# A change to a kernel

A Trainium2 kernel in raw Bass. Each change is traced through the code before it is run; then its result is given, and at the end why.

## The inputs

From the reference program:

~~~python
kernel_name = 'mk_decoder_preln_d1_seqx_r2_945b1c'
~~~

The reference program's inputs, by name, type and shape:

~~~text
x: float32 [4, 1024, 512]
ctx_1024: float32 [4, 64, 512]
mask_Bx1xSxS2_ik1: int32 [4, 1, 1024, 64]
L0_attn_W_qkv: float32 [512, 1536]
L0_attn_W_out: float32 [512, 512]
L0_attn_b_out: float32 [512]
L0_xattn_Wq: float32 [512, 512]
L0_xattn_bq: float32 [512]
L0_xattn_Wk: float32 [512, 512]
L0_xattn_bk: float32 [512]
L0_xattn_Wv: float32 [512, 512]
L0_xattn_bv: float32 [512]
L0_xattn_Wo: float32 [512, 512]
L0_ffn_w1: float32 [512, 2048]
L0_ffn_b1: float32 [2048]
L0_ffn_w2: float32 [2048, 512]
L0_ffn_b2: float32 [512]
~~~

## The kernel

This version passes the check below. Parts that the changes do not touch are left out, as marked.

~~~python
import concourse.bass as bass
from concourse import mybir
from contextlib import ExitStack
P = 128
BATCH, SEQ, E = 4, 1024, 512
EC = E // P
TILE = 512
NB = TILE // P
TILES = BATCH * SEQ // TILE
TILES_PER_BATCH = SEQ // TILE
KEYS = 64
HEADS, HEAD_DIM = 16, 32
PAIRS = HEADS // 2
# ... lines 14 to 18 left out
SELF_SCALE = float(E) ** -0.5
CROSS_SCALE = float(HEAD_DIM) ** -0.5
MASKED = -3.0e38
WARM_UP = 8
# ... lines 23 to 38 stand in the diff
FIRST_BANK = (0, 1, 5, 3)
def decoder_layer_program(nc, x, ctxT, mask, wqkvT, woutT, b_out, xwqT, bq, xwkT, bk, xwvT, bv, xwoT,
                          w1, b1, w2, b2, out):
    fp32, fp32r, i32 = mybir.dt.float32, mybir.dt.float32r, mybir.dt.int32
    ALU, ACT, AX = mybir.AluOpType, mybir.ActivationFunctionType, mybir.AxisListType
    def product(pe, out_ap, lhs, rhs, start, stop):
        pe.matmul(out_ap, lhs[1], rhs[0], start=start, stop=False)
        pe.matmul(out_ap, lhs[0], rhs[1], start=False, stop=False)
        return pe.matmul(out_ap, lhs[0], rhs[0], start=False, stop=stop)
    def f(ap):
        return ap.bitcast(fp32)
    def cols(n, width=P):
        return slice(n * width, (n + 1) * width)
# ... lines 52 to 57 left out
    with whole:
        def names(stack):
            def sb(name, shape, dt=fp32):
                return stack.enter_context(nc.sbuf_tensor(name, shape, dt))
            def pair(name, shape):
                return sb(name + "_hi", shape, fp32r), sb(name + "_lo", shape, fp32r)
            def sem(name):
                return stack.enter_context(nc.semaphore(name))
            return sb, pair, sem
        def at(hl, *index):
            return tuple(part[(slice(None),) + index] for part in hl)
        sb, pair, sem = names(whole)
        bank = [whole.enter_context(nc.psum_tensor(f"bank{i}", [P, TILE], fp32)) for i in range(8)]
        ident = sb("ident", [P, P])
        resid = sb("resid", [P, 2, NB, E])
        zn = sb("zn", [P, NB, E])
        zT_parts = sb("zT", [P, 2, EC, TILE], fp32r)
        zT = zT_parts[:, 0, :, :], zT_parts[:, 1, :, :]
        raws = sb("raws", [P, 2 * STAGES, E])
# ... lines 77 to 80 left out
        mv1, mv2, mv3 = sb("mv1", [P, NB, 2]), sb("mv2", [P, NB, 2]), sb("mv3", [P, NB, 2])
        ve1, ve2, ve3 = sb("ve1", [P, NB]), sb("ve2", [P, NB]), sb("ve3", [P, NB])
        rstd1, rstd2, rstd3 = sb("rstd1", [P, NB]), sb("rstd2", [P, NB]), sb("rstd3", [P, NB])
# ... lines 84 to 93 left out
        ln1, ln2, ln3 = (tuple(sem(f"{n}_{what}") for what in ("stats", "mv", "ve", "rstd", "ready"))
                         for n in ("ln1", "ln2", "ln3"))
        z1_ready, z2_ready, z3_ready = ln1[4], ln2[4], ln3[4]
        z1T_done, z1T_hi, z1T_lo = sem("z1T_done"), sem("z1T_hi"), sem("z1T_lo")
        z2T_done, z2T_hi, z2T_lo = sem("z2T_done"), sem("z2T_hi"), sem("z2T_lo")
# ... lines 99 to 101 left out
        proj_done, x2_ready = sem("proj_done"), sem("x2_ready")
        def chunks(ap):
            return ap.rearrange("p (c t) -> p c t", c=EC)
# ... lines 105 to 117 left out
        def norm_rows(dve, rows_of, mv, rstd, ln, t):
            dve.wait_ge(ln[3], t + 1)
            for i in range(NB):
                dve.tensor_scalar(zn[:, i, :], rows_of(i), mv[:, i, 0:1], rstd[:, i:i + 1],
                                  ALU.subtract, ALU.mult).then_inc(ln[4], 1)
        def transposed_rows(pe, ready, t, i, to_bank, done):
            pe.wait_ge(ready, NB * t + i + 1)
            for c in range(EC):
                last = pe.transpose(bank[to_bank][:, cols(c)], zn[:, i, cols(c)], ident[:, :])
            last.then_inc(done, 1)
        def transpose_high(act, i, from_bank, done, made, t):
            act.wait_ge(done, NB * t + i + 1)
            act.activation(zT[0][:, :, cols(i)], chunks(bank[from_bank][:, :]), ACT.Copy).then_inc(made, 1)
# ... lines 131 to 134 left out
        def transposed_chunks(pe, t, first_bank):
            pe.wait_ge(z1_ready, NB * (t + 1))
            for c in range(EC):
                for i in range(NB):
                    last = pe.transpose(bank[first_bank + c][:, cols(i)], zn[:, i, cols(c)], ident[:, :])
# ... lines 140 to 163 left out
        def second_residual(dve, b, i, slot, banks=PROJ_BANK):
            dve.wait_ge(proj_done, NB * b + i + 1)
            dve.tensor_tensor(resid[:, slot, i, :], bank[banks[i]][:, :], resid[:, slot, i, :], ALU.add
                              ).then_inc(x2_ready, 1)
        QUADS = P // SQUARE
# ... lines 169 to 175 left out
        with layer:
            sb, pair, sem = names(layer)
# ... lines 178 to 180 left out
            wqk = weight_views(0)
# ... lines 182 to 189 left out
            attn = pair("attn", [P, 4, TILE])
# ... lines 191 to 196 left out
            values_done, values_added = sem("values_done"), sem("values_added")
            bias_loaded = sem("bias_loaded")
            z1_cols = sb("z1_cols", [P, EC, TILE])
            values = [z1_cols[:, b, :] for b in range(BATCH)]
            ahead = [raws[:, i, :] for i in range(NB)]
            turned = raws[:, 0:NB, :].rearrange("p n e -> p (n e)").rearrange(
                "p (c q i t) -> p (c q) i t", c=EC, q=QUADS, i=NB)
# ... lines 204 to 209 stand in the diff
                return part_[:, c, :].rearrange("p (i r t) -> p i r t", r=QUADS, i=NB)
            RAWS = 2 * NB
            def raw(n):
# ... lines 213 to 218 left out
            def stats_ahead(dve, n, blocks):
                for i in blocks:
                    dve.wait_ge(ahead_loaded[i], 16 * n)
                dve.nop(nofuse=True)
                for i in blocks:
                    dve.bn_stats(stats1[:, i, :], ahead[i]).then_inc(ln1[0], 1)
            def aggregate(dve, n, mv, ln):
                dve.wait_ge(ln1[0], NB * (n + 1))
                dve.nop(nofuse=True)
                for i in range(NB):
                    dve.bn_aggr(mv[:, i, :], stats1[:, i, :]).then_inc(ln[1], 1)
# ... lines 230 to 236 left out
            with setup:
                sb, pair, sem = names(setup)
                PARTS = 8
# ... lines 240 to 257 left out
                with nc.Block() as block:
# ... lines 259 to 357 left out
                    def _(pe):
                        def fold(first_chunk, banks, done):
                            for c in range(EC):
# ... lines 361 to 366 left out
                                for m in range(EC):
                                    pe.matmul(bank[banks + m][:, :], part[1][:, n % PARTS, cols(m)],
                                              part[0][:, (n + 1) % PARTS, :], start=False, stop=False)
                                    last = pe.matmul(bank[banks + m][:, :], part[0][:, n % PARTS, cols(m)],
# ... lines 371 to 391 left out
                        for b in range(BATCH):
                            for c in range(EC // 2, EC):
                                last = value_share(b, c)
                            last.then_inc(values_done, 1)
            both = ExitStack()
# ... lines 397 to 410 stand in the diff
                mask_loaded, mask_ready = sem("mask_loaded"), sem("mask_ready")
                y_done, s1_done, v_done, pT_done, pv_done = (
                    sem("y_done"), sem("s1_done"), sem("v_done"), sem("pT_done"), sem("pv_done"))
                q_done, s2_done, o_done = sem("q_done"), sem("s2_done"), sem("o_done")
                y_hi, v_hi, pT_hi, q_hi, o_hi = sem("y_hi"), sem("v_hi"), sem("pT_hi"), sem("q_hi"), sem("o_hi")
                y_lo, v_lo, pT_lo, q_lo, o_lo = sem("y_lo"), sem("v_lo"), sem("pT_lo"), sem("q_lo"), sem("o_lo")
# ... lines 417 to 419 left out
                s2_masked, attn_full, attn_lo = sem("s2_masked"), sem("attn_full"), sem("attn_lo")
                keys_done, keys_out, keys_stored = sem("keys_done"), sem("keys_out"), sem("keys_stored")
                kv_loaded, kv_hi, kv_ready = sem("kv_loaded"), sem("kv_hi"), sem("kv_ready")
                x_biased, x1_ready = sem("x_biased"), sem("x1_ready")
# ... lines 424 to 443 left out
                def pipeline(engine, step, last_step, peeled=0):
                    step(0, None, 0)
                    step(1, 0, 1)
                    with engine.Fori(0, (TILES - 2 - peeled) // 2) as n:
                        for u in range(2):
                            step(2 * n + u + 2, 2 * n + u + 1, u)
                    for t in range(TILES - peeled, TILES):
                        step(t, t - 1, t % 2)
                    last_step(TILES - 1)
# ... lines 453 to 459 stand in the diff
                    return not (isinstance(a, int) and a >= TILES - 2)
                with nc.Block() as block:
                    @block.sync
                    def _(sp):
# ... lines 464 to 474 left out
                        for b in range(BATCH):
                            sp.wait_ge(values_added, b + 1)
                            sp.dma_start(values_dram[b, :, :], values[b]).then_inc(values_stored, 16)
                        sp.dma_start(b2_row[:, :], b2.partition_broadcast(P)).then_inc(b_loaded, 16)
                        def step(a, b, par):
                            if b is not None:
                                sp.wait_ge(kv_ready, len(BLOCKS) * (b + 1))
                                load_kv(b + 1)
                            if more(a):
                                sp.wait_ge(z1_turned, NB * (a + 1))
# ... lines 485 to 499 stand in the diff
                            if b is not None:
                                sp.wait_ge(s2_masked, PAIRS * (b + 1))
                                load_mask(b + 1)
                            if b is None:
                                sp.wait_ge(keys_out, EC)
                                sp.dma_start(keys_dram.rearrange("b p n -> p b n"),
                                             keysT.rearrange("p b c k -> p b (c k)")).then_inc(keys_stored, 16)
                            if isinstance(a, int) and a == TILES - 1:
                                for i in range(NB):
                                    sp.wait_ge(x1_ready, NB * a + i + 1)
                                    sp.dma_start(x_in[:, i, :], x2_dram[i, :, :]).then_inc(x_loaded[i], 16)
                            else:
# ... lines 512 to 529 stand in the diff
                    @block.gpsimd
                    def _(pool):
                        def silu_low(b, j):
                            pool.wait_ge(attn_full, PAIRS * b + j + 1)
                            pool.tensor_tensor(attn[1][:, j % 4, :], act_in[:, j % 3, :], f(attn[0][:, j % 4, :]),
                                               ALU.subtract).then_inc(attn_lo, 1)
                        def step(a, b, par):
# ... lines 537 to 542 left out
                            else:
                                pool.wait_ge(z2_ready, NB * a)
# ... lines 545 to 559 left out
                        def last_step(b):
# ... lines 561 to 565 left out
                    def _(act):
                        def y_high(a, m):
                            act.wait_ge(y_done, EC * a + m + 1)
                            act.activation(yv[0][:, m, :], bank[y_bank(a, m)][:, :], ACT.Copy).then_inc(y_hi, 1)
# ... lines 570 to 580 left out
                        def keys_high(b):
                            act.wait_ge(kv_loaded, 32 * (b + 1))
                            for hi, source in SECOND + [(hi, source) for (hi, _), source in BLOCKS]:
                                act.activation(hi, source, ACT.Copy).then_inc(kv_hi, 1)
                        def q_high(b, m):
                            act.wait_ge(q_done, EC * b + m + 1)
# ... lines 587 to 589 left out
                        def z1_high_now(a):
                            act.wait_ge(z1_moved, MOVES * a)
                            act.wait_ge(v_done, NB * a)
                            for c in range(EC):
                                z1_high(c)
                        def z1_high(c):
                            act.activation(by_blocks(zT[0], c), by_quads(c), ACT.Copy).then_inc(z1T_hi, 1)
                        def step(a, b, par):
                            if b is not None:
# ... lines 599 to 616 stand in the diff
                            act.wait_ge(s1_bias, a + 1)
                            for i in range(NB):
                                act.activation(prob[:, i, :], prob[:, i, :], ACT.Exp, bias=nbias[:, i:i + 1],
# ... lines 620 to 631 left out
                            act.activation(probT[0][:, :], bank[PROB_BANK][:, :], ACT.Copy).then_inc(pT_hi, 1)
                            if b is not None:
# ... lines 634 to 636 left out
                                silu(b, 7)
                                o_high(b, 2)
# ... lines 639 to 662 stand in the diff
                                q_high(b, m)
                            silu(b, 0)
# ... lines 665 to 679 left out
                            w1_high(act, 0)
                            w1_high(act, 1)
                            o_high(b, 2, LAST_OUT_BANK)
                            o_high(b, 3, LAST_OUT_BANK)
                            transpose_high(act, 3, FIRST_BANK[3], z3T_done, z3T_hi, 0)
                        pipeline(act, step, last_step)
                    @block.vector
                    def _(dve):
                        def low(hl, m, from_bank, hi_made, made, value):
                            dve.wait_ge(hi_made, value)
                            dve.tensor_tensor(hl[1][:, m, :], bank[from_bank][:, :], f(hl[0][:, m, :]),
                                              ALU.subtract).then_inc(made, 1)
                        def v_low(a, i):
                            low(yv, i, VALUE_BANK[i], v_hi, v_lo, NB * a + i + 1)
                        def y_low(a, m):
                            low(yv, m, y_bank(a, m), y_hi, y_lo, EC * a + m + 1)
                        def add_values():
                            dve.wait_ge(bias_loaded, 64)
                            for b in range(BATCH):
                                dve.wait_ge(values_done, b + 1)
                                dve.tensor_tensor(values[b], bank[b][:, :], bv_row[:, :], ALU.add
                                                  ).then_inc(values_added, 1)
                        def o_low(b, m, banks=OUT_BANK):
                            low(qo, m, banks[m], o_hi, o_lo, EC * b + m + 1)
                        def q_low(b, m):
                            for n, r in enumerate(HALVES):
                                dve.wait_ge(q_hi, 2 * (EC * b + m) + n + 1)
                                dve.scalar_tensor_tensor(qo[n][HALVES[1 - n], m, :], bank[m][r, :],
                                                         bq_col[r, m:m + 1], f(qo[n][r, m, :]), ALU.add,
                                                         ALU.subtract).then_inc(q_lo, 1)
                        def mask_scores(b, j, banks=SCORE_BANK):
                            dve.wait_ge(s2_done, PAIRS * b + j + 1)
                            if j >= 3:
                                dve.wait_ge(attn_lo, PAIRS * b + j - 2)
                            dve.scalar_tensor_tensor(act_in[:, j % 3, :], bank[banks[j]][:, :], CROSS_SCALE,
                                                     mask_f[:, :], ALU.mult, ALU.mult).then_inc(s2_masked, 1)
                        def x1_rows(i, par):
                            return resid[:, par, i, :]
                        def start_step(b):
                            dve.wait_ge(kv_hi, len(SECOND + BLOCKS) * b + len(SECOND) + HEADS_PER_CHUNK)
                            for (hi, lo), source in BLOCKS[:HEADS_PER_CHUNK]:
                                dve.tensor_tensor(lo, source, f(hi), ALU.subtract).then_inc(kv_ready, 1)
                        def z1_low(a, c):
                            dve.wait_ge(z1T_hi, EC * a + c + 1)
# ... lines 724 to 734 stand in the diff
                                    dve.transpose(turned[:, :, i, :], zn[:, i, :].rearrange(
                                        "p (b f) -> p b f", f=SQUARE)).then_inc(z1_turned, 1)
# ... lines 737 to 740 left out
                        def values_low(b):
                            dve.wait_ge(kv_hi, len(SECOND + BLOCKS) * (b + 1))
                            for (hi, lo), source in BLOCKS[HEADS_PER_CHUNK:]:
                                dve.tensor_tensor(lo, source, f(hi), ALU.subtract).then_inc(kv_ready, 1)
                        def step(a, b, par):
                            if b is not None:
# ... lines 747 to 750 left out
                                if more(a) and not first(b):
                                    rows_ahead(a + 1, b)
                                q_low(b, 0)
                                q_low(b, 1)
                                if not first(b):
# ... lines 756 to 768 stand in the diff
                                if first(b):
                                    values_low(b)
                                turn(a, range(2))
                                mask_scores(b, 3)
                            else:
                                add_values()
# ... lines 775 to 794 stand in the diff
                                dve.tensor_tensor(prob[:, i, :], self_scores(i, 0), causal[:, :], ALU.add
                                                  ).then_inc(s1_large, 1)
                            for i in range(NB):
                                dve.wait_ge(s1_large, NB * a + i + 1)
                                dve.tensor_tensor(prob[:, i, :], self_scores(i, 1), prob[:, i, :], ALU.add
                                                  ).then_inc(s1_masked, 1)
                            dve.wait_ge(s1_masked, NB * (a + 1))
                            dve.reduce_max(nmax[:, :], prob[:, :, :], AX.X, negate=True).then_inc(s1_max, 1)
# ... lines 803 to 832 left out
                            for i in range(NB):
                                dve.wait_ge(pv_done, NB * a + i + 1)
                                if b is not None and not first(b):
# ... lines 836 to 844 stand in the diff
                                if b is not None and i in (1, 2):
                                    o_low(b, i + 1)
                                dve.bn_stats(stats[:, i, :], x1_rows(i, par)).then_inc(ln2[0], 1)
                            dve.wait_ge(ln2[0], NB * (a + 1))
# ... lines 849 to 886 stand in the diff
                            q_low(b, 1)
                            mask_now(b)
# ... lines 889 to 911 left out
                    def _(pe):
                        def project(to_bank, lhs, rhs, done):
                            for c in range(EC):
                                last = product(pe, bank[to_bank][:, :], lhs(c), rhs(c), c == 0, c == EC - 1)
                            last.then_inc(done, 1)
                        def y_rows(a, m):
                            project(y_bank(a, m), lambda c: at(wqk, c, cols(m)), lambda c: at(zT, c), y_done)
                        def value_rows(i):
                            project(VALUE_BANK[i], lambda c: at(zT, c, cols(i)), lambda c: at(wvo, c), v_done)
                        def cross_scores(m, banks=SCORE_BANK):
                            for n in range(2):
# ... lines 923 to 925 left out
                                pe.matmul(bank[banks[j]][:, :], kb_hi[:, j, :], qo[n][:, m, :],
                                          start=False, stop=True).then_inc(s2_done, 1)
                        def cross_output(b, m, banks=OUT_BANK):
                            pe.wait_ge(attn_lo, PAIRS * b + 2 * m + 2)
                            for n in range(2):
                                j = 2 * m + n
# ... lines 932 to 938 stand in the diff
                                last.then_inc(proj_done, 1)
# ... lines 940 to 984 stand in the diff
                                              zT_parts[:, :, c, cols(i)], start=c == 0, stop=False)
                                    last = pe.matmul(self_scores(i, 1), yv[1][:, c, cols(i)],
                                                     zT[0][:, c, cols(i)], start=False, stop=c == EC - 1)
                                if i % 2 == 1:
                                    last.then_inc(s1_done, 1)
                            if b is not None:
                                pe.wait_ge(s2_masked, PAIRS * b + 3)
                            value_rows(1)
                            if b is not None:
                                pe.wait_ge(kv_ready, len(BLOCKS) * (b + 1))
                                pe.wait_ge(s2_masked, PAIRS * b + 4)
# ... lines 996 to 1004 left out
                            for i in range(NB):
                                last = pe.transpose(bank[PROB_BANK][:, cols(i)], prob[:, i, :], ident[:, :])
                            last.then_inc(pT_done, 1)
                            if b is not None:
                                for i in (2, 3):
# ... lines 1010 to 1016 stand in the diff
                                pe.wait_ge(s2_masked, PAIRS * (b + 1))
                            for i in range(NB):
                                pe.wait_ge(v_lo, NB * a + max(i, 1) + 1)
                                product(pe, bank[BLOCK_BANK[i]][:, :], at(probT, cols(i)), at(yv, i), True, True
                                        ).then_inc(pv_done, 1)
                            if b is not None:
                                cross_output(b, 2)
# ... lines 1024 to 1034 stand in the diff
                                        last = product(pe, key_chunk(m), at(wk, c, cols(m)),
# ... lines 1036 to 1055 stand in the diff
                            pe.wait_ge(q_lo, 2 * (EC * b + 1))
                            cross_scores(0, LAST_SCORE_BANK)
                            queries(b, [3])
                            pe.wait_ge(x2_ready, NB * b)
                            pe.wait_ge(q_lo, 2 * (EC * b + 2))
# ... lines 1061 to 1063 left out
                            pe.wait_ge(q_lo, 2 * (EC * b + 3))
                            pe.wait_ge(s2_masked, PAIRS * b + 2)
# ... lines 1066 to 1068 left out
                            pe.wait_ge(q_lo, 2 * (EC * b + 4))
# ... lines 1070 to 1072 left out
                            pe.wait_ge(s2_masked, PAIRS * b + 6)
# ... lines 1074 to 1078 left out
                            pe.wait_ge(s2_masked, PAIRS * (b + 1))
                            pe.wait_ge(o_lo, EC * b + 2)
                            for i in range(NB):
                                output_share(i, 1, LAST_PROJ_BANK)
                            cross_output(b, 2, LAST_OUT_BANK)
                            cross_output(b, 3, LAST_OUT_BANK)
                            transposed_rows(pe, z3_ready, 0, 3, FIRST_BANK[3], z3T_done)
                            for c in (2, 3):
                                pe.wait_ge(o_lo, EC * b + c + 1)
                                for i in range(NB):
                                    output_share(i, c, LAST_PROJ_BANK)
                        pipeline(pe, step, last_step)
        feed = ExitStack()
        with feed:
            sb, pair, sem = names(feed)
            w2p = pair("w2p", [P, FC, E])
            hid = pair("hid", [P, 4, TILE])
            gelu_out = sb("gelu_out", [P, 2, TILE])
            z3_cols = sb("z3_cols", [P, EC, TILE])
# ... lines 1098 to 1113 left out
            with nc.Block() as block:
                @block.sync
                def _(sp):
                    def step(t, more, par):
# ... lines 1118 to 1146 left out
                def _(pool):
# ... lines 1148 to 1162 left out
                    def step(t, more, par):
# ... lines 1164 to 1298 left out
~~~

## The check

Each version is built for the chip and then run in the instruction-level simulator with its race detector on. The run must end, and the outputs must be finite and agree with the reference within bounds. A version can fail by a data race, a semaphore race, a deadlock, NaN or inf, wrong values, a read of memory that it has not written, or a refusal by the build. The simulator fills memory that was never written with NaN and refuses most reads of bytes that still belong to an earlier tile.

## Change 1, to the kernel above

~~~diff
--- before.py
+++ after.py
@@ -23,16 +23,17 @@
 STAGES = 3
 SQUARE = 32
 LINE = 128
-VALUE_BANK = (5, 6, 7, 0)
+VALUE_BANK = (0, 6, 7, 5)
 SELF_BANK = (4, 3)
-PROB_BANK = 5
+PROB_BANK = 0
 KEY_BANK = (7, 5)
 SCORE_BANK = (4, 5, 6, 7, 1, 2, 3, 4)
-OUT_BANK = (7, 0, 1, 5)
+OUT_BANK = (7, 5, 1, 0)
 BLOCK_BANK = (2, 3, 4, 6)
-FIRST_Z2_BANK = (4, 6, 7, 5)
-FIRST_Y_BANK = (4, 1, 2, 3)
-PROJ_BANK = (7, 0, 1, 5)
+Y_BANK = (2, 3, 4, 6)
+FIRST_Y_BANK = (4, 6, 5, 7)
+PROJ_BANK = (7, 5, 1, 0)
+END_PROJ_BANK = (7, 0, 1, 5)
 LAST_SCORE_BANK = (6, 7, 4, 5, 2, 6, 3, 4)
 LAST_OUT_BANK = (7, 6, 4, 6)
 LAST_PROJ_BANK = (0, 1, 2, 7)
@@ -204,6 +205,16 @@
             ahead_loaded, z1_turned = [sem(f"ahead_loaded{i}") for i in range(NB)], sem("z1_turned")
             z1_moved = sem("z1_moved")
             MOVES = 16 * QUADS * QUADS
+            z2_turned, z2_moved = sem("z2_turned"), sem("z2_moved")
+            def move_squares(engine, source, rows, moved):
+                for r in rows:
+                    for q in range(QUADS):
+                        engine.dma_start(
+                            z1_cols[cols(q, SQUARE), :, :].rearrange(
+                                "f c (r n) -> f c r n", r=QUADS)[:, :, r, :],
+                            source[cols(r, SQUARE), 0:NB, :].rearrange(
+                                "f c (q n) -> f c q n", q=QUADS)[:, :, q, :]
+                            ).then_inc(moved, 16)
             def by_quads(c):
                 return z1_cols[:, c, :].rearrange("p (r i t) -> p i r t", r=QUADS, i=NB)
             def by_blocks(part_, c):
@@ -397,14 +408,17 @@
             with both:
                 sb, pair, sem = names(both)
                 yv = pair("yv", [P, EC, TILE])
+                scratch = sb("scratch", [P, NB, E])
+                turned2 = scratch[:, :, :].rearrange("p n e -> p (n e)").rearrange(
+                    "p (c q i t) -> p (c q) i t", c=EC, q=QUADS, i=NB)
                 HALVES = cols(0, P // 2), cols(1, P // 2)
-                act_in = sb("act_in", [P, 3, TILE])
-                keysT = act_in[:, 0:2, :].rearrange("p s (b c k) -> p (s b) c k", b=BATCH // 2, c=EC)
+                act_in = scratch[:, 0:3, :]
+                keysT = raws[:, NB:NB + 2, :].rearrange("p s (b c k) -> p (s b) c k", b=BATCH // 2, c=EC)
                 mask_i = sb("mask_i", [P, TILE], i32)
                 mask_f = f(mask_i[:, :])
                 keys_now = sb("keys_now", [P, EC, KEYS])
                 values_now = sb("values_now", [P, E])
-                prob = sb("prob", [P, NB, P])
+                prob = scratch[:, 3, :].rearrange("p (i k) -> p i k", i=NB)
                 probT = pair("probT", [P, TILE])
                 nmax, nbias = sb("nmax", [P, NB]), sb("nbias", [P, NB])
                 sums, den, rden = sb("sums", [P, NB]), sb("den", [P, NB]), sb("rden", [P, NB])
@@ -453,7 +467,9 @@
                 def first(t):
                     return isinstance(t, int) and t == 0
                 def y_bank(a, m):
-                    return FIRST_Y_BANK[m] if first(a) else m
+                    return FIRST_Y_BANK[m] if first(a) else Y_BANK[m]
+                def proj_bank(a):
+                    return PROJ_BANK if more(a) else END_PROJ_BANK
                 def more(a):
                     return not (isinstance(a, int) and a == TILES - 1)
                 def twice_more(a):
@@ -485,15 +501,8 @@
                                 if first(a):
                                     sp.wait_ge(values_stored, 16 * BATCH)
                                 else:
-                                    sp.wait_ge(z1T_lo, EC * (a + 1))
-                                for r in range(QUADS):
-                                    for q in range(QUADS):
-                                        sp.dma_start(
-                                            z1_cols[cols(q, SQUARE), :, :].rearrange(
-                                                "f c (r n) -> f c r n", r=QUADS)[:, :, r, :],
-                                            raws[cols(r, SQUARE), 0:NB, :].rearrange(
-                                                "f c (q n) -> f c q n", q=QUADS)[:, :, q, :]
-                                            ).then_inc(z1_moved, 16)
+                                    sp.wait_ge(z2T_lo, EC * a)
+                                move_squares(sp, raws, range(QUADS), z1_moved)
                             if twice_more(a):
                                 sp.wait_ge(z1_moved, MOVES * (a + 1))
                                 load_ahead(sp, a + 2)
@@ -512,18 +521,23 @@
                                 for i in range(NB):
                                     sp.wait_ge(x1_ready, NB * a + i + 1)
                                     load_x(sp, a + 1, i)
-                            if b is not None:
-                                store_x2(b, 1 - par)
-                            else:
+                            if b is None:
                                 sp.wait_ge(keys_stored, 16)
                                 sp.wait_ge(values_stored, 16 * BATCH)
                                 load_kv(0)
+                            if more(a):
+                                sp.wait_ge(z1T_lo, EC * (a + 2))
+                                sp.wait_ge(z2_turned, NB * (a + 1))
+                                move_squares(sp, scratch, range(QUADS // 2), z2_moved)
+                            if b is not None:
+                                store_x2(b, 1 - par)
                         def store_x2(b, slot):
                             for i in range(NB):
                                 sp.wait_ge(x2_ready, NB * b + i + 1)
                                 sp.dma_start(x2_dram[b * NB + i, :, :], resid[:, slot, i, :]
                                              ).then_inc(x2_stored[i], 16)
                         def last_step(b):
+                            sp.wait_ge(z2_moved, MOVES * (TILES - 1))
                             for c in range(STAGES):
                                 load_ff_weights(sp, c)
                         pipeline(sp, step, last_step, peeled=2)
@@ -599,18 +613,9 @@
                                 keys_high(b)
                                 for m in range(EC - 1):
                                     q_high(b, m)
-                                if not first(b):
-                                    act.wait_ge(z1_moved, MOVES * a)
-                                    act.wait_ge(q_done, EC * (b + 1))
-                                    z1_high(0)
                                 q_high(b, EC - 1)
-                                if not first(b):
-                                    for c in range(1, EC):
-                                        z1_high(c)
                                 for j in range(4):
                                     silu(b, j)
-                            if b is not None and first(b):
-                                y_high(a, EC - 1)
                             else:
                                 for m in range(EC):
                                     y_high(a, m)
@@ -639,24 +644,29 @@
                                 o_high(b, 3)
                             else:
                                 v_high(a, 3)
-                                z1_high_now(1)
+                                z1_high_now(a + 1)
                                 for m in range(EC):
                                     if m % 2 == 0:
                                         act.wait_ge(keys_done, m // 2 + 1)
                                     act.activation(keysT[:, :, m, :], key_chunk(m).rearrange(
                                         "p (b k) -> p b k", b=BATCH), ACT.Identity, bias=bk_col[:, m:m + 1]
                                         ).then_inc(keys_out, 1)
-                            if first(a):
-                                y_high(1, 0)
-                                y_high(1, 1)
+                            if more(a):
+                                if b is not None:
+                                    z1_high_now(a + 1)
+                                act.wait_ge(z1T_lo, EC * (a + 2))
+                                act.wait_ge(z2_turned, NB * (a + 1))
+                                move_squares(act, scratch, range(QUADS // 2, QUADS), z2_moved)
+                                y_high(a + 1, 0)
+                                y_high(a + 1, 1)
+                                act.wait_ge(z2_moved, MOVES * (a + 1))
+                                for c in range(EC):
+                                    act.activation(by_blocks(attn[0], c), by_quads(c), ACT.Copy).then_inc(z2T_hi, 1)
+                                y_high(a + 1, 2)
+                                y_high(a + 1, 3)
+                            else:
                                 for i in range(NB):
-                                    act.wait_ge(z2T_done, i + 1)
-                                    act.activation(attn[0][:, :, cols(i)], chunks(bank[FIRST_Z2_BANK[i]][:, :]),
-                                                   ACT.Copy).then_inc(z2T_hi, 1)
-                                y_high(1, 2)
-                            else:
-                                for i in range(NB):
-                                    transpose_high(act, i, BLOCK_BANK[i], z2T_done, z2T_hi, a)
+                                    transpose_high(act, i, BLOCK_BANK[i], z2T_done, z2T_hi, 0)
                         def last_step(b):
                             keys_high(b)
                             for m in range(3):
@@ -724,11 +734,21 @@
                             dve.tensor_tensor(by_blocks(zT[1], c), by_quads(c), f(by_blocks(zT[0], c)), ALU.subtract
                                               ).then_inc(z1T_lo, 1)
                         def rows_ahead(n, b):
-                            if b is not None:
-                                dve.wait_ge(z2T_done, NB * (b + 1))
                             norm_rows(dve, lambda i: ahead[i], mv1, rstd1, ln1, n)
                             dve.wait_ge(z1_ready, NB * (n + 1))
                             dve.nop(nofuse=True)
+                        def turn2(a, b):
+                            dve.wait_ge(z2_ready, NB * (a + 1))
+                            if b is not None:
+                                dve.wait_ge(attn_lo, PAIRS * (b + 1))
+                            dve.nop(nofuse=True)
+                            for i in range(NB):
+                                dve.transpose(turned2[:, :, i, :], zn[:, i, :].rearrange(
+                                    "p (b f) -> p b f", f=SQUARE)).then_inc(z2_turned, 1)
+                        def z2_low(a, c):
+                            dve.wait_ge(z2T_hi, EC * a + c + 1)
+                            dve.tensor_tensor(by_blocks(attn[1], c), by_quads(c), f(by_blocks(attn[0], c)), ALU.subtract
+                                              ).then_inc(z2T_lo, 1)
                         def turn(a, blocks):
                             if more(a):
                                 for i in blocks:
@@ -756,13 +776,8 @@
                                     mask_now(b)
                                 q_low(b, 2)
                                 if not first(b):
-                                    z1_low(a, 0)
+                                    values_low(b)
                                 q_low(b, EC - 1)
-                                if not first(b):
-                                    for c in range(1, EC):
-                                        z1_low(a, c)
-                                if not first(b):
-                                    values_low(b)
                                 dve.wait_ge(mask_ready, b + 1)
                                 for j in range(3):
                                     mask_scores(b, j)
@@ -775,20 +790,17 @@
                                 stats_ahead(dve, 1, range(NB))
                             if b is not None:
                                 turn(a, range(2, NB))
-                            if b is not None and first(b):
-                                y_low(a, EC - 1)
-                            else:
+                            if b is None:
                                 for m in range(EC):
                                     y_low(a, m)
-                                    if b is None:
-                                        if m == 0:
-                                            aggregate(dve, 1, mv1, ln1)
-                                        elif m == 1:
-                                            rows_ahead(1, None)
-                                        elif m == 2:
-                                            turn(a, range(3))
-                                        else:
-                                            turn(a, [3])
+                                    if m == 0:
+                                        aggregate(dve, 1, mv1, ln1)
+                                    elif m == 1:
+                                        rows_ahead(1, None)
+                                    elif m == 2:
+                                        turn(a, range(3))
+                                    else:
+                                        turn(a, [3])
                             for i in range(NB):
                                 if i % 2 == 0:
                                     dve.wait_ge(s1_done, 2 * a + i // 2 + 1)
@@ -836,9 +848,6 @@
                                     dve.wait_ge(x2_stored[i], 16 * b)
                                 dve.tensor_tensor(x1_rows(i, par), bank[BLOCK_BANK[i]][:, :], x_in[:, i, :],
                                                   ALU.add).then_inc(x1_ready, 1)
-                            if b is None:
-                                for c in range(EC):
-                                    z1_low(1, c)
                             dve.wait_ge(x1_ready, NB * (a + 1))
                             dve.nop(nofuse=True)
                             for i in range(NB):
@@ -849,38 +858,40 @@
                             dve.nop(nofuse=True)
                             for i in range(NB):
                                 dve.bn_aggr(mv2[:, i, :], stats[:, i, :]).then_inc(ln2[1], 1)
-                            if twice_more(a):
-                                stats_ahead(dve, a + 2, (0, 1))
-                            elif not more(a):
+                            if more(a):
+                                for c in range(EC):
+                                    z1_low(a + 1, c)
+                                norm_rows(dve, lambda i: x1_rows(i, par), mv2, rstd2, ln2, a)
+                                turn2(a, b)
+                                if b is not None:
+                                    for i in range(3):
+                                        second_residual(dve, b, i, 1 - par)
+                                if twice_more(a):
+                                    stats_ahead(dve, a + 2, (0, 1))
+                                if b is not None:
+                                    second_residual(dve, b, 3, 1 - par)
+                                y_low(a + 1, 0)
+                                if twice_more(a):
+                                    stats_ahead(dve, a + 2, (2, 3))
+                                    aggregate(dve, a + 2, mv1, ln1)
+                                y_low(a + 1, 1)
+                                for c in range(EC):
+                                    z2_low(a, c)
+                                y_low(a + 1, 2)
+                                y_low(a + 1, 3)
+                            else:
                                 next_stats(dve, TILES, (0, 1))
-                            norm_rows(dve, lambda i: x1_rows(i, par), mv2, rstd2, ln2, a)
-                            if b is not None:
-                                second_residual(dve, b, 0, 1 - par)
-                                second_residual(dve, b, 1, 1 - par)
-                            if b is not None:
-                                second_residual(dve, b, 2, 1 - par)
-                            if first(a):
-                                y_low(1, 0)
-                                y_low(1, 1)
-                                for i in range(NB):
-                                    dve.wait_ge(z2T_hi, i + 1)
-                                    dve.tensor_tensor(attn[1][:, :, cols(i)], chunks(bank[FIRST_Z2_BANK[i]][:, :]),
-                                                      f(attn[0][:, :, cols(i)]), ALU.subtract).then_inc(z2T_lo, 1)
-                                y_low(1, 2)
-                            else:
+                                norm_rows(dve, lambda i: x1_rows(i, par), mv2, rstd2, ln2, a)
+                                for i in range(3):
+                                    second_residual(dve, b, i, 1 - par, END_PROJ_BANK)
                                 for i in range(NB):
                                     transpose_low(dve, i, BLOCK_BANK[i], z2T_hi, z2T_lo, a)
-                            if twice_more(a):
-                                stats_ahead(dve, a + 2, (2, 3))
-                                aggregate(dve, a + 2, mv1, ln1)
-                            elif not more(a):
                                 next_stats(dve, TILES, (2, 3))
-                            if b is not None:
-                                second_residual(dve, b, 3, 1 - par)
+                                second_residual(dve, b, 3, 1 - par, END_PROJ_BANK)
                         def last_step(b):
                             aggregate(dve, TILES, mv3, ln3)
                             start_step(b)
-                            dve.wait_ge(z2T_done, NB * (b + 1))
+                            dve.wait_ge(z2T_done, NB)
                             norm_rows(dve, lambda i: x_in[:, i, :], mv3, rstd3, ln3, 0)
                             q_low(b, 0)
                             values_low(b)
@@ -932,7 +943,7 @@
                                 last = product(pe, bank[banks[m]][:, :], at(vb, j), at(attn, j % 4),
                                                n == 0, n == 1)
                             last.then_inc(o_done, 1)
-                        def output_share(i, c, banks=PROJ_BANK):
+                        def output_share(i, c, banks):
                             last = product(pe, bank[banks[i]][:, :], at(qo, c, cols(i)), at(wo, c),
                                            c == 0, c == EC - 1)
                             if c == EC - 1:
@@ -940,45 +951,36 @@
                         def queries(b, chunks_):
                             pe.wait_ge(z2T_lo, NB * (b + 1))
                             for m in chunks_:
-                                if m < 2 and not first(b):
-                                    pe.wait_ge(x2_ready, NB * b - 2 + m)
-                                if first(b):
-                                    pe.wait_ge(y_lo, EC + min(m, 2) + 1)
+                                if more(b):
+                                    pe.wait_ge(y_lo, EC * (b + 1) + (m if m >= 2 else 0))
+                                    if m < 2 and not first(b):
+                                        pe.wait_ge(x2_ready, NB * b - m)
                                     project(m, lambda c: at(wq, c, cols(m)), lambda c: at(attn, c), q_done)
                                 else:
+                                    if m < 2:
+                                        pe.wait_ge(x2_ready, NB * b - 2 + m)
                                     project(m, lambda c: at(wq, c, cols(m)), lambda c: at(zT, c), q_done)
                         def step(a, b, par):
                             if b is not None:
                                 queries(b, range(EC))
                                 if not first(b):
                                     pe.wait_ge(x2_ready, NB * b)
+                                pe.wait_ge(y_lo, EC * (a + 1))
                                 pe.wait_ge(kv_ready, len(BLOCKS) * b + HEADS_PER_CHUNK)
                                 for m in range(2):
                                     pe.wait_ge(q_lo, 2 * (EC * b + m + 1))
                                     cross_scores(m)
-                            if b is not None and first(b):
-                                pe.wait_ge(q_lo, 2 * EC * (b + 1))
-                                y_rows(a, EC - 1)
-                            elif b is None:
+                            if b is None:
                                 for m in range(EC):
-                                    if m > 0:
-                                        pe.wait_ge(values_added, m + 1)
                                     y_rows(a, m)
-                            else:
-                                for m, c in [(m, 0) for m in range(EC)] + [(m, c) for m in range(EC)
-                                                                           for c in range(1, EC)]:
-                                    if m == 0:
-                                        pe.wait_ge(z1T_lo, EC * a + c + 1)
-                                    if c == 0:
-                                        pe.wait_ge(q_lo, 2 * (EC * b + m + 1))
-                                    last = product(pe, bank[m][:, :], at(wqk, c, cols(m)), at(zT, c),
-                                                   c == 0, c == EC - 1)
-                                    if c == EC - 1:
-                                        last.then_inc(y_done, 1)
-                            if b is not None:
-                                pe.wait_ge(s2_masked, PAIRS * b + 2)
+                                pe.wait_ge(values_added, 1)
                             value_rows(0)
                             pe.wait_ge(y_lo, EC * (a + 1))
+                            if b is not None:
+                                pe.wait_ge(s2_masked, PAIRS * b + 1)
+                                pe.wait_ge(q_lo, 2 * EC * (b + 1))
+                            else:
+                                pe.wait_ge(values_added, EC)
                             for i in range(NB):
                                 for c in range(EC):
                                     pe.matmul(self_scores(i, slice(None)), yv[0][:, c, cols(i)],
@@ -1010,7 +1012,6 @@
                                     pe.wait_ge(o_lo, EC * b + i - 1)
                                     value_rows(i)
                             else:
-                                pe.wait_ge(values_added, 1)
                                 value_rows(3)
                             pe.wait_ge(pT_lo, a + 1)
                             if b is not None:
@@ -1024,11 +1025,11 @@
                                 cross_output(b, 3)
                                 if first(b):
                                     pe.wait_ge(wo_lo, EC)
-                                for i in range(3):
+                                for i in range(NB if more(a) else 3):
                                     for c in range(EC):
                                         if i == 0:
                                             pe.wait_ge(o_lo, EC * b + c + 1)
-                                        output_share(i, c)
+                                        output_share(i, c, proj_bank(a))
                             else:
                                 for m in range(EC):
                                     for c in range(EC):
@@ -1036,20 +1037,16 @@
                                                        at(ctx2, c, slice(None), 0), c == 0, c == EC - 1)
                                     if m % 2 == 1:
                                         last.then_inc(keys_done, 1)
-                            if first(a):
-                                pe.wait_ge(z1T_lo, 2 * EC)
-                                y_rows(1, 0)
-                                y_rows(1, 1)
-                                pe.wait_ge(keys_out, EC)
-                                for i in range(NB):
-                                    transposed_rows(pe, z2_ready, a, i, FIRST_Z2_BANK[i], z2T_done)
-                                y_rows(1, 2)
+                            if more(a):
+                                pe.wait_ge(x1_ready, NB * (a + 1))
+                                pe.wait_ge(z1T_lo, EC * (a + 2))
+                                for m in range(EC):
+                                    y_rows(a + 1, m)
                             else:
                                 for i in range(NB):
                                     transposed_rows(pe, z2_ready, a, i, BLOCK_BANK[i], z2T_done)
-                            if b is not None:
                                 for c in range(EC):
-                                    output_share(3, c)
+                                    output_share(3, c, END_PROJ_BANK)
                         def last_step(b):
                             queries(b, range(3))
                             pe.wait_ge(kv_ready, len(BLOCKS) * b + HEADS_PER_CHUNK)
~~~

### Trace

1. The hunks in diff order.
   - Bank tuples: VALUE_BANK, PROB_BANK, OUT_BANK and PROJ_BANK are permuted. Y_BANK and END_PROJ_BANK are new and FIRST_Z2_BANK goes.
   - New semaphores z2_turned and z2_moved, and a `move_squares` helper writing z1_cols.
   - `scratch` [P,4,512] replaces act_in and prob. turned2 covers all of it, and keysT moves to raws slots 4 and 5.
   - y_bank uses Y_BANK, and `proj_bank(a)` tests `more(a)`.
   - SP: the z1 move waits on z2T_lo, and a half z2 move is added for `more(a)`.
   - ACT: z1_high moves to the end of the step before. A `more(a)` branch does the other half move, y_high of a+1 and z2 into attn. Its else branch keeps transpose_high with t = 0.
   - DVE: turn2 and z2_low are added, and the step tail is split on `more(a)`.
   - PE: queries split on `more(b)`. y_rows of a+1 are issued at the end of the step under `more(a)`, and the else branch keeps the transposes and END_PROJ_BANK.

2. Does scratch fit its old space? act_in was 3*512*4 = 6144 bytes per partition and prob 4*128*4 = 2048. Scratch is 8192 bytes, the same. The slices keep the shapes [P,3,TILE] and [P,NB,P].

3. Does turn2 overwrite live scratch? It waits `attn_lo, PAIRS * (b + 1)`, so the pool has read every act_in of b. prob is last read by PE's transposes, which precede the pv products, and DVE has passed `pv_done` before x1. In the other direction, the next mask_scores needs s2_done, hence queries, hence z2T_lo, hence z2_moved. The squares have left scratch by then.

4. Is z1_cols shared safely? In step a, SP moves z1 for a+1 after z2T_lo EC*a, that is, after z2_low of a-1 has read it. For a = 0 it waits values_stored. The z2 move waits z1T_lo EC*(a+2). The initial tile gives 4 and z1_low(a+1) brings the total to EC*(a+2) (8 at a = 0, 20 at a = 3), so z1 has been read. The order holds for the steps where both moves occur.

5. Can z2_moved be met by a half count? Each engine issues 2 rows times 4 q = 8 DMAs of 16, so both halves give 256 = MOVES. ACT waits MOVES*(a+1), the full total. The next step's moves wait on z1T_lo EC*(a+3), which ACT reaches only after that wait. No partial count suffices, in line with the Trainium skill's DMA page, where only the full count means that the data landed.

6. keysT in raws 4 and 5: `ahead` is slots 0 to 3, so the two do not overlap. ACT writes the slots before `keys_out`, and SP reads them after it. The users of raw(n) are left out.

7. Banks at the first trips. Step 0 puts y in banks 4, 6, 5 and 7 while the values occupy 0 to 3. value_rows(0) waits `values_added, 1` for bank 0, and the scores in banks 4 and 3 wait y_lo EC and values_added EC. At the end, y_rows(1) goes to banks 2, 3, 4 and 6 after `x1_ready, NB * (a + 1)`, when DVE has read the BLOCK_BANK results. In queries(0), m = 2 on bank 2 waits y_lo 4+2, so y of banks 2 and 3 has been read; m = 3 waits 4+3. For b from 1 to 6, m = 0 and 1 wait x2_ready 4b and 4b-1, matching PROJ_BANK 0 at i = 3 and 1 at i = 2. These match.

8. Is yv free when y_high(a+1,0) writes it? ACT first waits z1T_lo EC*(a+2). DVE issues those after x1_ready, hence after pv_done, so the value products have read yv. attn[0] is written after y_high(a+1,1), whose y_done comes after PE's cross_output. Both are ordered.

9. The branches on `more(a)` now need their last trip. The code is `return not (isinstance(a, int) and a == TILES - 1)`, with TILES = 4*1024/512 = 8. How is a = 7 passed on each engine? `pipeline` has `peeled=0` by default and runs `engine.Fori(0, (TILES - 2 - peeled) // 2)` with `2 * n + u + 2`. SP calls `pipeline(sp, step, last_step, peeled=2)`: two loop trips cover a = 2 to 5, and a = 6 and 7 are Python ints.

10. ACT calls `pipeline(act, step, last_step)` with no peeling. Fori runs (8-2)//2 = 3 trips, n = 0 to 2, so a = 2, 3, 4, 5, 6, 7 all come from the loop variable, and range(8, 8) is empty. In that traced body `isinstance(a, int)` is false, so `more(a)` is True and the else branch is never emitted for ACT. The old ACT step printed no test of `more(a)`, only `first(a)` and `first(b)`, which are right inside the loop. ACT's call line does not stand in the diff.

11. The runtime trip a = 7 on ACT: b is not None, so `z1_high_now(a + 1)` runs with argument 8 and waits `z1_moved, MOVES * 8` = 2048. SP issues z1 moves under `if more(a)` with a int at 6 and 7, so the moves come from a = 0 to 6 only. The total is 7*256 = 1792. No other line shown increments z1_moved. ACT stops there for ever.

12. PE calls `pipeline(pe, step, last_step)`, also unpeeled. At a = 7 it emits the more branch and waits `z1T_lo, EC * (a + 2)` = 36. Tiles 0 to 7 supply 8*4 = 32. Any ninth group would need z1T_hi from ACT, which is stuck. DVE's pipeline call is left out. If it is peeled, its else branch waits for transposes from PE that the loop body does not contain. If it is not, z1_low(8) waits on ACT. The hang follows in both cases.

13. Could the later ints in last_step rescue this? `last_step(TILES - 1)` comes after the loop on each engine, so neither ACT nor PE reaches it. SP's own last step waits `z2_moved, MOVES * (TILES - 1)`, which the seven ACT halves and seven SP halves meet. It cannot move z1 again.

14. Weighing: the buffer and bank reuse traced for the early trips closes by named waits, and no build limit shows. The fault on the final trip holds on every schedule: ACT and PE take the "more tiles" branch for tile 7 because their loops are not peeled, and wait for a tile 8 that SP never moves. The run is expected to reach step 7 and hang, with 1792 against 2048 on z1_moved and at most 32 against 36 on z1T_lo. An earlier race in left-out lines is possible but unsupported.

Verdict before the run: it deadlocks (chance of passing: 4 in 100).

### Result

The version failed with a data race.

~~~text
PsumBankConflict: PSUM bank conflict (core 0): DVE READ(bank0) and the earlier PE WRITE(bank0) both use PSUM bank 0, partitions 0-31, and nothing orders them: the earlier instruction is PE instruction #2315 and engine DVE is only synchronized with PE instructions through #2296.
Prior Instruction I-4430 :  PE Matmult out=[dt.float32@bank0_set:[[512, 128], [1, 512]]] in=[dt.float32r@w1_parts_set+13312:[[16384, 128], [1, 512]], dt.float32r@qo_lo_set+1408:[[2048, 128], [1, 128]]] start_tensor_calc=False stop_tensor_calc=False tile_size=(128, 128) tile_position=(0, 0) 
Current Instruction I-3088 : DVE TensorTensor wait:S[proj_done]>=26 out=[dt.float32@resid_set+512:[[4096, 128], [1, 512]]] in=[dt.float32@bank0_set:[[512, 128], [1, 512]], dt.float32@resid_set+512:[[4096, 128], [1, 512]]] op=AluOpType.add  update:S[x2_ready]++1
~~~

## Trying a fix

Steps 10 and 12 found it: ACT and PE are unpeeled. At tile 7 PE's #2315 writes `output_share(3, 2)` to `PROJ_BANK[3]`, bank 0; DVE's proj_done>=26 (b = 6, i = 1) reads `END_PROJ_BANK[1]`, also 0. Peeling must be even: `peeled=1` would skip tile 6.

~~~diff
--- before.py
+++ after.py
@@ -693,5 +693,5 @@
                             o_high(b, 3, LAST_OUT_BANK)
                             transpose_high(act, 3, FIRST_BANK[3], z3T_done, z3T_hi, 0)
-                        pipeline(act, step, last_step)
+                        pipeline(act, step, last_step, peeled=2)
                     @block.vector
                     def _(dve):
@@ -1085,5 +1085,5 @@
                                 for i in range(NB):
                                     output_share(i, c, LAST_PROJ_BANK)
-                        pipeline(pe, step, last_step)
+                        pipeline(pe, step, last_step, peeled=2)
         feed = ExitStack()
         with feed:
~~~

Two loop trips cover tiles 2 to 5, and 6 and 7 become ints. At 7 PE then uses `END_PROJ_BANK`, as DVE does, and ACT turns z2 by `z2T_done` 1 to 4. Neither waits for tile 8, and z2_moved ends at 7 * 256. The branches for tile 7 and the last step run for the first time, so a hidden fault there or in left-out lines is the main risk; the printed bank waits close. Chance of passing: 84 in 100.

The patched version passed the check.

The pass confirms the two `peeled=2` edits together; the ACT edit was not run alone, and the patched version was not run on a chip. By the code, the PE edit removes the reported conflict, and the ACT edit removes the wait of step 11. Together they cure the fault and give up no part of the change: tiles 6 and 7 are written out, and tile 7 takes the branches that the change wrote for it. The forecast says the tile 7 branches "run for the first time". DVE's else branch had already been entered: the failing read stands in it.

## Why change 1 failed

The deciding rule is on the Trainium skill's PSUM page: TensorE writing while VectorE reads one bank and quadrant raises an error, and the read can return wrong data. On a chip DVE would also add a bank that does not hold block 1's result. Before the change, PE's shares and DVE's `second_residual` both used `PROJ_BANK` in every `step`, so for these banks it did not matter that one engine saw a Python int and the other a loop value.

The trace in hindsight. Steps 9 to 12 found the unpeeled calls and the branch taken on tile 7, but followed only waits. Step 12 said that DVE's else branch, if peeled, "waits for transposes from PE". It skipped the loop standing before `transpose_low`: `second_residual(dve, b, i, 1 - par, END_PROJ_BANK)`. Step 7 checked `PROJ_BANK` and never set it against `END_PROJ_BANK`, where i = 1 differs (5 against 0).

PE issues its shares before it waits `x1_ready` and z1T_lo for y_rows, so the conflict comes before the hang that step 14 ranked first. Step 14's claim of a hang on every schedule did not ask what ran earlier in the same step. It also allowed for a race only in left-out lines, while both accesses of this one are printed.

That DVE is peeled could be inferred: `next_stats(dve, TILES, (0, 1))` stood under `elif not more(a)` in the passing kernel, and `last_step` aggregates those statistics.

The predicted waits recount correctly (1792 against 2048, 32 against 36), but the run failed on the conflict and reported no hang. The patched version has neither wait, since ACT and PE are peeled.

To carry over. When a trace-time test of the tile index picks PSUM banks, check on every engine whether the tile that the test singles out is a Python int or a loop value, and compare the banks that producer and consumer then use before following the waits to a hang.
